# A change to a kernel

A Trainium2 kernel in raw Bass for eight cores. Each change is traced through the code before it is run; then its result is given, and at the end why.

## The inputs

From the reference program:

~~~python
kernel_name = 'mk_prb_d2_jaxref_r8_d1d3a8'
~~~

The reference program's inputs, by name, type and shape, before any split over the cores:

~~~text
L0_attn_x: float32 [4, 1024, 128]
L0_attn_WQ: float32 [128, 128]
L0_attn_WK: float32 [128, 128]
L0_attn_WO: float32 [128, 128]
L0_attn_Winv: float32 [128, 128]
L0_attn_U_b: float32 [128, 64]
L0_attn_V_b: float32 [128, 64]
L0_attn_W_b: float32 [128, 64]
L0_attn_bias_b: float32 [128]
L0_attn_U_t: float32 [128, 64]
L0_attn_V_t: float32 [128, 64]
L0_attn_W_t: float32 [128, 64]
L0_attn_X_t: float32 [128, 64]
L0_attn_bias_t: float32 [128]
L0_attn_alpha_bi: float32 []
L0_attn_alpha_tri: float32 []
L0_ffn_W1: float32 [8, 128, 512]
L0_ffn_b1: float32 [8, 512]
L0_ffn_W2: float32 [8, 256, 128]
L0_ffn_b2: float32 [8, 128]
L0_ffn_Wr: float32 [128, 8]
L0_ffn_br: float32 [8]
L1_attn_c_attn_w: float32 [128, 384]
L1_attn_c_attn_b: float32 [384]
L1_attn_c_proj_w: float32 [128, 128]
L1_attn_c_proj_b: float32 [128]
L1_ffn_w_freq_real: float32 [128, 128]
L1_ffn_w_freq_imag: float32 [128, 128]
L1_ffn_bias: float32 [128]
~~~

## The kernel

This version passes the check below. Parts that the changes do not touch are left out, as marked.

~~~python
from contextlib import ExitStack
import numpy as np
import concourse.bass as bass
from concourse import mybir
F32 = mybir.dt.float32
F32R = mybir.dt.float32r
ALU = mybir.AluOpType
ACT = mybir.ActivationFunctionType
AX = mybir.AxisListType
B, T, D, R = 4, 1024, 128, 64
E, HF = 8, 256
NH, HD = 16, 8
ST = 4
MASK = -10000.0
FAR = -1.0e38
EPS = 1e-5
N_CORES = 8
HALVES = N_CORES // B
P = 128
OWN = T // HALVES
NO = OWN // P
NG = OWN // ST
NTL = NO + 1
TOK = NTL * P
NX = NO + ST
CHUNKS = ((0, 3), (3, 5))
R_AT = (4, 2)
WARM = (23, 2)
LN2_AT = 5
QK_AT = E - 1
X2B = (6, 3)
SCALE = float(np.float32(1) / np.sqrt(np.float32(HD)))
LN1 = (slice(0, 3), slice(3, NX))
KW = 2 * NG + P
HG = 4
GH = NH // HG
KQ = 3 * HD
KM = KQ + 2
KC = TOK + NG
KO = 26
KB = 28
PARTS = ("own", "other", "local")
EARLY = dict(ident=P, Wr=E, br=E, desc=E, flag=1, nflag=1, otherm=1, low=2)
# ... lines 44 to 46 left out
def columns(pack):
    at, out = 0, {}
    for name, n in pack.items():
        out[name] = slice(at, at + n)
        at += n
    return out, at
class Chain:
    def __init__(self, eng, sem):
        self.eng, self.sem, self.n = eng, sem, 0
    def __call__(self, ins):
        self.n += 1
        ins.then_inc(self.sem, 1)
        self.eng.wait_ge(self.sem, self.n)
PAIRS = NO // 2
UNITS = HG * PAIRS
PW = 2 * P
MID = CHUNKS[0][1] * P
PIECES = [[("Q", 0, MID), ("K", 0, MID), ("K", MID, TOK), ("Q", MID, OWN)],
          [("Q", 0, MID), ("K", 0, MID), ("K", MID, TOK), ("Q", MID, OWN)],
         [("Q", 0, MID), ("K", 0, MID), ("K", MID, TOK), ("Q", MID, OWN)],
         [("K", 0, OWN), ("K", OWN, TOK), ("Q", 0, OWN)]]
MISC = "VYKMU"
MB = 6
LEAD_MB = (6, 7, 6, 7, 4, 5, 6, 7, 4, 5, 4, 7, 5, 6, 4)
AB = (0, 1, 2)
SB = (3, 4, 5)
FB = (0, 1)
OB = 7
V_SLOTS = (((2, 5),), ((5, 6), (0, 2)))
EARLY_STEPS = [("K", 0, 0), ("K", 0, 1)]
GAP_STEPS = [("V", 0, 0), ("K", 1, 0), ("K", 1, 1), ("K", 2, 0)]
def late_steps():
    steps = [("K", 0, 2), ("V", 0, 1), ("A", 0, 0), ("A", 0, 1), ("K", 0, 3), ("A", 0, 2), ("K", 1, 2), ("A", 0, 3),
             ("K", 1, 3), ("N", 0, 0), ("A", 1, 0), ("K", 2, 1), ("Y", 0, 0), ("M", 0, 0), ("A", 1, 1), ("K", 2, 3)]
    ends = [("K", 2, 2), ("K", 3, 0), ("K", 3, 1), ("K", 3, 2), ("Y", 0, 1)]
    for u in range(UNITS):
        more = u + 1 < UNITS
        steps += [("G", u, 0)]
        steps += [("A", u + 1, 2)] * more
        steps += [("G", u, 1)]
        steps += [("A", u + 1, 3)] * more
        if u:
            steps += [("P", u - 1, i) for i in range(len(PARTS))] + [("O", u - 1, 0)]
        steps += [("N", u + 1, 0)] * more
        if u + 2 < UNITS:
            steps += [("A", u + 2, 0)]
        steps += [("B", u, 0), ("L", u, 0)]
        steps += [("M", u + 1, 0)] * more
        steps += [("T", u - 1, 0)] * (u > 0)
        steps += [("B", u, 1), ("L", u, 1)]
        if u + 2 < UNITS:
            steps += [("A", u + 2, 1)]
        steps += ends[u:u + 1]
    u = UNITS - 1
    return steps + [("U", 0, 0), ("P", u, 0), ("P", u, 1), ("F", 0, 0), ("P", u, 2), ("O", u, 0), ("T", u, 0), ("U", 1, 0),
                    ("F", 1, 0)]
STEPS = late_steps()
ALL_STEPS = EARLY_STEPS + GAP_STEPS + STEPS
PIECE = {step[1:]: n for n, step in enumerate(s for s in ALL_STEPS if s[0] == "K")}
DVE_PIECE = PIECE[0, 2]
def fill_banks():
    steps = sum(kind in MISC for kind, _, _ in ALL_STEPS)
    order = LEAD_MB + (MB,) * (steps - len(LEAD_MB))
    return [(b, order[:n].count(b)) for n, b in enumerate(order)]
def score_fills():
    return {step: 2 * k for k, step in enumerate(s for s in STEPS if s[0] in "GL")}
FILLS = fill_banks()
SCORES = score_fills()
FILL_OF = {step: n for n, step in enumerate(s for s in ALL_STEPS if s[0] in MISC)}
FILLS_OF = {b: sum(f[0] == b for f in FILLS) for b in (4, 5, 6, 7)}
SLOTS = 4
class Walk:
    def run(self, do, steps):
        for step in steps:
            self.step = step
            do(self, *step)
    def fills(self):
        return FILL_OF[self.step]
    def misc(self):
        return FILLS[self.fills()][0]
    def of_bank(self):
        return FILLS[self.fills()][1]
    def piece(self):
        return PIECE[self.step[1:]]
def build(nc, a, out):
    with ExitStack() as ctx:
        def sb(name, shape, dt=F32):
            return ctx.enter_context(nc.sbuf_tensor(name, shape, dt))
        def sem(name):
            return ctx.enter_context(nc.semaphore(name))
        banks = ctx.enter_context(nc.psum_tensor("banks", [P, 8, 512], F32))
        bank = [banks[:, i, :] for i in range(8)]
# ... lines 139 to 158 left out
        KE = 6
# ... lines 160 to 167 left out
        CW = max(hi - lo for lo, hi in CHUNKS) * P
# ... lines 169 to 172 left out
        identr = sb("identr", [P, P], F32R)
        xn2, xn2T = sb("xn2", [P, NTL, D]), sb("xn2T", [P, TOK])
        xn2h, xn2l = sb("xn2h", [P, TOK], F32R), sb("xn2l", [P, TOK], F32R)
        wreph, wrepl = sb("wreph", [P, 2, NH, 32], F32R), sb("wrepl", [P, 2, NH, 32], F32R)
        wrep = w1["wrep"].rearrange("p (k h e) -> p k h e", k=2, h=NH)
        bqs, bl, lowq = sb("bqs", [P, HG]), sb("bl", [P, 2, HG]), sb("lowq", [P, 1])
        aT, G = sb("aT", [P, 2, D]), sb("G", [P, D])
# ... lines 180 to 216 left out
        bb_ready, g_ps, g_sb = sem("bb_ready"), sem("g_ps"), sem("g_sb")
# ... lines 218 to 223 left out
        xn2_ready, xn2_ps, xn2T_ready, xn2l_ready = sem("xn2_ready"), sem("xn2_ps"), sem("xn2T_ready"), sem("xn2l_ready")
        wreph_ready, wrepl_ready, identr_ready = sem("wreph_ready"), sem("wrepl_ready"), sem("identr_ready")
# ... lines 226 to 236 left out
        def sub(c, t):
            return slice((t - CHUNKS[c][0]) * P, (t - CHUNKS[c][0] + 1) * P)
        def strided(lo, hi):
            return slice(TOK + lo // ST, TOK + min(hi, OWN) // ST)
        def every(lo, hi):
            return slice(ST - 1, min(hi, OWN) - lo, ST)
        def converted(piece):
            if piece == DVE_PIECE:
                return k0_ready, 1
            return qk_ready, piece + (piece < DVE_PIECE)
        def last_keys(g):
            return max(PIECE[g, m] for m, v in enumerate(PIECES[g]) if v[0] == "K")
        def values_of(tile, h):
            lo = (tile * NH + h) * (HD + 1)
            return vall[:, lo:lo + 32]
        def pair(p):
            return slice(p * PW, (p + 1) * PW)
        def misc_full(eng, wk):
            eng.wait_ge(m_ps, wk.fills() + 1)
        @block.sync
        def _(sp):
            sp.dma_start(x[:, LN1[0], :], a["x"][:, LN1[0], :]).then_inc(x_in, 16)
            sp.dma_start(x[:, LN1[1], :], a["x"][:, LN1[1], :]).then_inc(xo_in, 16)
            for e in range(E):
                sp.dma_start(experts[:, e, :], a["experts"][e]).then_inc(expert_in[e], 16)
                if e == 1:
                    sp.dma_start(pack0[:, 0:B1], a["pack0"][:, 0:B1]).then_inc(pack0_in, 16)
                if e == 3:
                    sp.dma_start(rcount[:, :], a["rcount"]).then_inc(rcount_in, 16)
            sp.dma_start(pack1[:, :], a["pack1"]).then_inc(pack1_in, 16)
            for i in range(2):
                sp.wait_ge(out_ready, i + 1)
                sp.dma_start(out[:, 2 * i:2 * i + 2, :], x[:, 2 * i:2 * i + 2, :]).then_inc(out_done, 16)
            sp.wait_ge(out_done, 2 * 16)
        @block.scalar
        def _(act):
            S = nc.scalar
# ... lines 274 to 277 left out
            def xn2_out(c):
                act.wait_ge(xn2_ps, c + 1)
                S.activation(xn2h[:, cols[c]], bank[X2B[c]][:, 0:width[c]], ACT.Copy).then_inc(xn2h_ready, 1)
            def xn2T_out(c):
                act.wait_ge(xn2l_ready, c + 1)
                S.activation(xn2T[:, cols[c]], bank[X2B[c]][:, 0:width[c]], ACT.Copy).then_inc(xn2T_ready, 1)
            def high(e):
                act.wait_ge(expert_in[e], 16)
                S.activation(W1h[e], experts[:, e, 0:2 * HF], ACT.Copy).then_inc(w1h_ready, 1)
            def xT_out(c):
                act.wait_ge(xl_ready, c + 1)
                S.activation(xnT[:, cols[c]], bank[6 + c][:, 0:width[c]], ACT.Copy).then_inc(xT_ready, 1)
            def xh_out(c):
                act.wait_ge(xT_ps, c + 1)
                S.activation(xh[:, cols[c]], bank[6 + c][:, 0:width[c]], ACT.Copy).then_inc(xh_ready, 1)
            def layer1(wk, kind, g, i):
                if kind == "K":
                    misc_full(act, wk)
                    side, lo, hi = PIECES[g][i]
                    piece, n = wk.piece(), hi - lo
                    if piece >= SLOTS:
                        act.wait_ge(*converted(piece - SLOTS))
                    act.wait_ge(identr_ready, 4)
                    o = bank[wk.misc()][:, 0:n]
                    if piece == DVE_PIECE:
# ... lines 303 to 308 left out
                    S.activation(hp[piece % SLOTS][:, 0:n], o, ACT.Identity, scale=(lowq[:, :], e_["low"][:, 1:2])[k],
                                 bias=bl[:, k, g:g + 1]).then_inc(hp_ready if piece == DVE_PIECE else m_used[wk.misc()], 1)
                elif kind == "V":
                    misc_full(act, wk)
# ... lines 313 to 321 left out
                elif kind in "GL":
                    for m in range(2):
                        f, r = SCORES[wk.step] + m, 2 * i + m
                        act.wait_ge(s_ps, f + 1)
                        if g >= 2:
                            act.wait_ge(p_used, len(PARTS) * (g - 1))
                        n, at = (2 * PW, 2 * r * PW) if kind == "G" else (PW, (2 * GH + r) * PW)
                        S.activation(pT[:, g % 2, at:at + n], bank[SB[f % 3]][:, 0:n], ACT.Exp).then_inc(p_ready, 1)
                elif kind == "O":
                    act.wait_ge(p_used, len(PARTS) * (g + 1))
                    if g >= 2:
                        act.wait_ge(t_used, g - 1)
# ... lines 334 to 344 left out
            def weights_out():
                act.wait_ge(pack0_in, 16)
                S.activation(bb[:, 0:1], w["bias_b"], ACT.Identity, scale=w["al_bi"], bias=w["bias_b"]).then_inc(bb_ready, 1)
                act.wait_ge(set1_ps, 1)
                S.activation(w["vb"][:, R:2 * R], bank[4][:, 0:R], ACT.Copy)
                S.activation(w["wb"][:, R:2 * R], bank[4][:, R:2 * R], ACT.Copy)
                S.activation(woT[:, :], bank[4][:, 2 * R:2 * R + D], ACT.Copy).then_inc(set1_sb, 1)
                act.wait_ge(bb_ready, 1)
                S.activation(bb[:, 1:2], w["bias_t"], ACT.Identity, scale=w["al_tri"], bias=bb[:, 0:1]).then_inc(bb_ready, 1)
            def others():
                act.wait_ge(ln_ready, 2)
                for t in range(NTL, NX):
                    S.activation(xst[:, t, :], x[:, t, :], ACT.Identity, scale=ln[:, 5, t:t + 1],
                                 bias=ln[:, 6, t:t + 1]).then_inc(xno_ready, 1)
                act.wait_ge(early_in, 16)
                S.activation(identr[:, :], ident, ACT.Copy).then_inc(identr_ready, 1)
            def folded():
                act.wait_ge(set2_ps, 1)
                S.activation(L[:, :], bank[6][:, 0:6 * R], ACT.Copy)
                S.activation(Lh[:, 0:6 * R], bank[6][:, 0:6 * R], ACT.Copy)
                S.activation(Lh[:, 6 * R:7 * R], w["xt"], ACT.Copy)
                S.activation(UB[:, :], bank[6][:, 6 * R:6 * R + D], ACT.Identity, scale=w["al_rows"])
                S.activation(UT, bank[7][0:R, 0:D], ACT.Identity, scale=w["al_tri"][0:R, :])
                S.activation(b2a[0:1, :], bank[7][0:1, D:2 * D], ACT.Copy).then_inc(set2_sb, 1)
            def z_high(c):
                act.wait_ge(z_ready, 2 * c + 1)
                S.activation(zh[:, cols[c]], z[:, cols[c]], ACT.Copy).then_inc(zh_ready, 1)
            def half_difference():
                act.wait_ge(dif_ready, 1)
                S.activation(gs[:, 3, :], gs[:, 2, :], ACT.Tanh, scale=0.5).then_inc(tanh_ready, 1)
            def routing_out():
                act.wait_ge(small_in, 2 * 16)
                act.wait_ge(w9_ps, 1)
                S.activation(w9T[:, 0:512], bank[6][R:R + E + 1, :], ACT.Copy)
                S.activation(w9T[:, 512:TOK], bank[6][R + 32:R + 32 + E + 1, 0:P], ACT.Copy).then_inc(w9T_ready, 1)
            for c in range(2):
                n = width[c]
                for e in range(E):
# ... lines 383 to 416 left out
                    if c == 0 and e == E - 1:
                        act.wait_ge(pack1_in, 16)
                        S.activation(wreph[:, :, :, :], wrep, ACT.Copy).then_inc(wreph_ready, 1)
                        act.wait_ge(mask_ready, 1)
                        S.activation(mloc_r[:, :], mloc[:, :], ACT.Copy).then_inc(identr_ready, 1)
                        S.activation(lowq[:, :], e_["low"][:, 0:1], ACT.Copy, scale=SCALE)
                        S.activation(bl[:, 1, :], w1["bqk"][:, HG:2 * HG], ACT.Identity, scale=e_["low"][:, 1:2])
                        S.activation(bqs[:, :], w1["bqk"][:, 0:HG], ACT.Copy, scale=SCALE).then_inc(identr_ready, 1)
                        act.wait_ge(identr_ready, 3)
                        S.activation(bl[:, 0, :], bqs[:, :], ACT.Identity, scale=e_["low"][:, 0:1]).then_inc(identr_ready, 1)
                    if c == 1 and e == 1:
                        act.wait_ge(rank_ps, 1)
# ... lines 429 to 434 left out
                        S.activation(bvT[:, :], bank[7][:, 0:P], ACT.Copy).then_inc(rows_ready, 1)
                    if c == 1 and e == LN2_AT:
                        xn2_out(0)
                    if c == 1 and e == LN2_AT + 1:
                        xn2T_out(0)
                        act.wait_ge(shift_ps, 1)
                        S.activation(shift[:, :], bank[7][:, 0:D], ACT.Copy).then_inc(shift_sb, 1)
                    if c == 1 and e == QK_AT:
                        wk.run(layer1, EARLY_STEPS)
            S.activation(ln[:, 4, 0:1], ones[:, 0:1], ACT.Exp)
            wk.run(layer1, GAP_STEPS[0:2])
            act.wait_ge(g_ps, 1)
            S.activation(aT[:, :, :], bank[0][:, 0:2 * D].rearrange("p (k n) -> p k n", k=2), ACT.Copy,
                         scale=1.0 / D).then_inc(g_sb, 1)
            xn2_out(1)
            wk.run(layer1, GAP_STEPS[2:3] + STEPS[0:1])
            xn2T_out(1)
            act.wait_ge(g_ps, 2)
            S.activation(G[:, :], bank[1][:, 0:D], ACT.Copy).then_inc(g_sb, 1)
            wk.run(layer1, GAP_STEPS[3:] + STEPS[1:])
        @block.gpsimd
        def _(pool):
            G_ = nc.gpsimd
            link = Chain(pool, g_chain)
            link(G_.memset(power[:, :], -0.5))
            G_.memset(qm[:, :, :].bitcast(F32), 0.0).then_inc(warm_ready, 1)
            G_.memset(ones[:, :], 1.0)
            G_.memset(w9[:, :, 0:1], 1.0).then_inc(g_const, 1)
            def root(t, turn):
                pool.wait_ge(var_ready, turn)
                G_.tensor_tensor(ln[:, 2, t], ln[:, 1, t], power[:, t], ALU.pow).then_inc(root_ready, 1)
            def low(e):
                pool.wait_ge(w1h_ready, e + 1)
                G_.tensor_tensor(W1l[e], experts[:, e, 0:2 * HF], W1h[e].bitcast(F32),
                                 ALU.subtract).then_inc(w1l_ready, 1)
# ... lines 470 to 472 left out
            low(2)
            pool.wait_ge(xn_ready, 2)
            pool.wait_ge(xno_ready, ST - 1)
            G_.tensor_tensor(gsum[:, 0, :], xst[:, NO, :], xst[:, NO + 1, :], ALU.add)
            link(G_.tensor_tensor(gsum[:, 1, :], xst[:, NO + 2, :], xst[:, NO + 3, :], ALU.add))
            G_.tensor_tensor(gsum[:, 2, :], gsum[:, 0, :], gsum[:, 1, :], ALU.add).then_inc(gsum_ready, 1)
            low(3)
            low(4)
            pool.wait_ge(set2_sb, 1)
            G_.tensor_tensor(Ll[:, 0:6 * R], L[:, :], Lh[:, 0:6 * R].bitcast(F32), ALU.subtract)
            G_.tensor_tensor(Ll[:, 6 * R:7 * R], w["xt"], Lh[:, 6 * R:7 * R].bitcast(F32), ALU.subtract).then_inc(Ll_ready, 1)
            def z_low(c):
                pool.wait_ge(zh_ready, c + 1)
                G_.tensor_tensor(zl[:, cols[c]], z[:, cols[c]], zh[:, cols[c]].bitcast(F32), ALU.subtract).then_inc(zl_ready, 1)
            z_low(0)
# ... lines 488 to 491 left out
            def masks_transposed():
                G_.memset(rank[:, :], 0.0)
                G_.memset(pick[:, :, :], 0.0)
                link(G_.memset(mloc[:, :], 0.0))
                pool.wait_ge(early_in, 16)
                for k in range(2):
                    rows = pick[:, k, :].rearrange("p (r e) -> p r e", r=GH)
# ... lines 499 to 512 left out
            def clear():
                link(G_.memset(nm[:, :, :, :, :].bitcast(F32), 0.0))
                link(G_.memset(nm[:, :, :, :, KO].rearrange("p k t r -> p (k t) r").bitcast(F32), 1.0))
                for half in range(2):
                    for t in range(2):
                        last = G_.memset(nm[64 * half:64 * half + 64, :, t, :, KB + 2 * t + half].bitcast(F32), 1.0)
                    link(last)
                G_.memset(vall[:, (2 + NO) * NH * (HD + 1):], 0.0)
                G_.memset(vaug[:, 0:2, :, HD:HD + 1], 1.0)
                pool.wait_ge(twice_ready, 2)
                link(G_.tensor_copy(vaug[:, 2:, :, HD], twice[:, 1:2].unsqueeze(2).broadcast_to([P, NO, NH])))
                pool.sem_inc(mask_ready, 1)
            def masks_clear():
                link(G_.memset(mask1[:, :, :], 0.0))
            def masks_global():
                G_.affine_select(out=mask1[:, :, NG:2 * NG], in_=mask1[:, :, NG:2 * NG], compare_op=ALU.is_ge, fill=MASK,
                                 base=-(ST - 1), pattern=[[P, NO], [-ST, NG]], channel_multiplier=1)
                pool.wait_ge(early_in, 16)
                G_.tensor_tensor(mask1[:, :, 0:NG], ones[:, 0:NO * NG].rearrange("p (t k) -> p t k", t=NO),
                                 e_["otherm"].unsqueeze(2).broadcast_to([P, NO, NG]), ALU.mult)
            def masks_local():
                link(G_.affine_select(out=mask1[:, :, 2 * NG:KW], in_=mask1[:, :, 2 * NG:KW], compare_op=ALU.is_ge,
                                      fill=MASK, base=0, pattern=[[0, NO], [-1, P]], channel_multiplier=1))
                for lo, other in ((0, 64), (64, 0)):
                    last = G_.memset(mask1[lo:lo + 64, :, 2 * NG + other:2 * NG + other + 64], FAR)
                link(last)
                pool.sem_inc(mask_ready, 1)
            def weights_low():
                pool.wait_ge(wreph_ready, 1)
                G_.tensor_tensor(wrepl[:, :, :, :], wrep, wreph[:, :, :, :].bitcast(F32),
                                 ALU.subtract).then_inc(wrepl_ready, 1)
# ... lines 544 to 549 left out
            root(slice(*CHUNKS[0]), 3)
            def layer1(wk, kind, g, i):
                if kind == "K":
                    side, lo, hi = PIECES[g][i]
                    piece, n = wk.piece(), hi - lo
                    if piece == DVE_PIECE:
                        pool.wait_ge(k0_ready, 1)
                    else:
                        halves = kt[piece % SLOTS][:, 0:n], hp[piece % SLOTS][:, 0:n]
                        pool.wait_ge(m_used[wk.misc()], wk.of_bank() + 1)
                        if side == "K" and lo < OWN:
                            at = every(lo, hi)
                            G_.tensor_tensor(ks[g][:, strided(lo, hi)], halves[0][:, at], halves[1][:, at].bitcast(F32),
                                             ALU.subtract)
                        dst = qs[:, g, lo:hi] if side == "Q" else ks[g][:, lo:hi]
                        G_.tensor_tensor(dst, halves[0], halves[1].bitcast(F32), ALU.subtract).then_inc(qk_ready, 1)
                    if piece == last_keys(g):
                        pool.wait_ge(*converted(piece))
                        pool.wait_ge(rows_ready, 1)
                        G_.tensor_tensor(km[:, g, :, :], ks[g][:, OWN:KC].bitcast(F32).unsqueeze(1).broadcast_to([P, 2, PW]),
                                         marks[:, :, :], ALU.add).then_inc(km_ready, 1)
                elif kind == "Y" and i == 1:
                    pool.wait_ge(shift_sb, 1)
                    pool.wait_ge(m_used[wk.misc()], wk.of_bank() + 1)
                    G_.tensor_tensor(x[:, 0:NO, :], x[:, 0:NO, :], shift[:, :].unsqueeze(1).broadcast_to([P, NO, D]),
                                     ALU.add).then_inc(shifted, 1)
            wk = Walk()
            wk.run(layer1, EARLY_STEPS)
            root(slice(*CHUNKS[1]), 4)
            wk.run(layer1, GAP_STEPS + STEPS)
        @block.vector
        def _(dve):
            link = Chain(dve, d_chain)
            V = nc.vector
            def variance(t):
                for k in range(t.start, t.stop):
                    last = V.bn_aggr(moments[:, k, :], stats[:, k, :])
                link(last)
                V.tensor_scalar(ln[:, 1, t], moments[:, t, 1], EPS, None, ALU.add).then_inc(var_ready, 1)
            def inverse_sd(t, turn):
                mean = moments[:, t, 0]
                var, r, s0, rstd, nmr = (ln[:, k, t] for k in (1, 2, 3, 5, 6))
                dve.wait_ge(root_ready, turn)
                link(V.tensor_tensor(s0, r, r, ALU.mult))
                link(V.scalar_tensor_tensor(out=s0, in0=s0, scalar=-0.5, in1=var, op0=ALU.mult, op1=ALU.mult))
                link(V.scalar_tensor_tensor(out=rstd, in0=s0, scalar=1.5, in1=r, op0=ALU.add, op1=ALU.mult))
                if turn == 2:
                    link(V.scalar_tensor_tensor(out=nmr, in0=mean, scalar=-1.0, in1=rstd, op0=ALU.mult, op1=ALU.mult))
            def normalise(dst, t):
                return V.tensor_scalar(dst[:, t, :], x[:, t, :], moments[:, t, 0:1], ln[:, 5, t:t + 1],
                                       ALU.subtract, ALU.mult)
            def statistics(lo, hi):
                for t in range(lo, hi):
                    last = V.bn_stats(stats[:, t, :], x[:, t, :])
                return last
            def normalise1(c):
                inverse_sd(LN1[c], c + 1)
                dve.sem_inc(ln_ready, 1)
                for t in range(*CHUNKS[c]):
                    last = normalise(xst, t)
                last.then_inc(xn_ready, 1)
            def x_low(c):
                dve.wait_ge(xh_ready, c + 1)
                V.tensor_tensor(xl[:, cols[c]], bank[6 + c][:, 0:width[c]], xh[:, cols[c]].bitcast(F32),
                                ALU.subtract).then_inc(xl_ready, 1)
# ... lines 615 to 626 left out
            def best_one():
                dve.wait_ge(lg_ps, 2)
                dve.wait_ge(early_in, 16)
                link(V.tensor_tensor(lg[:, :, :], bank[5][:, 3 * D:3 * D + NTL * E].rearrange("p (t e) -> p t e", t=NTL),
                                     e_["br"].unsqueeze(1).broadcast_to(wide), ALU.add))
                dve.sem_inc(lg_used, 1)
                top(lg[:, :, :], gt[:, 0, :, :], gs[:, 0, :], gs[:, 3, :])
            def second_best():
                link(V.scalar_tensor_tensor(out=gt[:, 1, :, :], in0=gt[:, 0, :, :], scalar=-3.0e38, in1=lg[:, :, :],
                                            op0=ALU.mult, op1=ALU.add))
                top(gt[:, 1, :, :], gt[:, 2, :, :], gs[:, 1, :], gs[:, 3, :])
                V.tensor_tensor(gs[:, 2, :], gs[:, 1, :], gs[:, 0, :], ALU.subtract).then_inc(dif_ready, 1)
            wide = [P, NTL, E]
            def top(logits, hot, best, tmp):
                link(V.tensor_reduce(best, logits, AX.X, ALU.max))
                link(V.tensor_tensor(hot, logits, best.unsqueeze(2).broadcast_to(wide), ALU.is_equal))
                link(V.tensor_tensor(hot, hot, e_["desc"].unsqueeze(1).broadcast_to(wide), ALU.mult))
                link(V.tensor_reduce(tmp, hot, AX.X, ALU.max))
                link(V.tensor_tensor(hot, hot, tmp.unsqueeze(2).broadcast_to(wide), ALU.is_equal))
            def running_sums():
                dve.wait_ge(g_const, 1)
                for c in range(2):
                    lo, hi = cols[c].start, min(cols[c].stop, OWN)
                    dve.wait_ge(xT_ready, c + 1)
                    link(V.tensor_tensor_scan(zs[:, lo:hi], ones[:, lo:hi], xnT[:, lo:hi], zs[:, lo - 1:lo] if lo else 0.0,
                                              ALU.mult, ALU.add))
                V.tensor_tensor(carry[:, 1:2], zs[:, OWN - 1:OWN], e_["nflag"], ALU.mult)
            def others_sums():
                dve.wait_ge(gT_ps, 1)
                link(V.tensor_tensor_scan(zs[:, OWN:TOK], ones[:, 0:NG], bank[7][:, 3 * D:4 * D], 0.0, ALU.mult, ALU.add))
                link(V.tensor_tensor(carry[:, 0:1], zs[:, TOK - 1:TOK], e_["flag"], ALU.mult))
            def running_means():
                dve.wait_ge(rcount_in, 16)
                for k, part in ((0, slice(0, MID)), (0, slice(MID, OWN)), (1, slice(OWN, TOK))):
                    V.scalar_tensor_tensor(out=z[:, part], in0=zs[:, part], scalar=carry[:, k:k + 1], in1=rcount[:, part],
                                           op0=ALU.add, op1=ALU.mult).then_inc(z_ready, 1)
            def routing():
                dve.wait_ge(tanh_ready, 1)
                V.tensor_scalar(gs[:, 0, :], gs[:, 3, :], -0.5, 0.5, ALU.mult, ALU.add)
                link(V.tensor_scalar(gs[:, 1, :], gs[:, 3, :], 0.5, 0.5, ALU.mult, ALU.add))
                V.tensor_tensor(gt[:, 0, :, :], gt[:, 0, :, :], gs[:, 0, :].unsqueeze(2).broadcast_to(wide), ALU.mult)
                link(V.tensor_tensor(gt[:, 2, :, :], gt[:, 2, :, :], gs[:, 1, :].unsqueeze(2).broadcast_to(wide), ALU.mult))
                V.tensor_tensor(w9[:, :, 1:E + 1], gt[:, 0, :, :], gt[:, 2, :, :], ALU.add).then_inc(w9_ready, 1)
            def statistics2(c, lo, hi):
                dve.wait_ge(y_used, c * E + E)
                return statistics(lo, hi)
            def normalise2(c):
                for t in range(*CHUNKS[c]):
                    last = normalise(xn2, t)
                last.then_inc(xn2_ready, 1)
            def tokens_low(c):
                dve.wait_ge(xn2h_ready, c + 1)
                V.tensor_tensor(xn2l[:, cols[c]], bank[X2B[c]][:, 0:width[c]], xn2h[:, cols[c]].bitcast(F32),
                                ALU.subtract).then_inc(xn2l_ready, 1)
            def weigh(c, e):
                k = c * E + e
                dve.wait_ge(w9_ready, 1)
                dve.wait_ge(y_ps, k + 1)
                if k:
                    dve.wait_ge(y_used, k)
                for t in range(*CHUNKS[c]):
                    last = V.scalar_tensor_tensor(out=x[:, t, :], in0=bank[4 + e % 2][:, sub(c, t)],
                                                  scalar=w9[:, t, e + 1:e + 2], in1=x[:, t, :],
                                                  op0=ALU.mult, op1=ALU.add)
                last.then_inc(y_used, 1)
# ... lines 692 to 752 left out
            weigh(1, E - 1)
            def layer1(wk, kind, g, i):
                if kind == "K" and wk.piece() == DVE_PIECE:
                    side, lo, hi = PIECES[g][i]
# ... lines 757 to 815 left out
            wk = Walk()
            wk.run(layer1, EARLY_STEPS)
            link(statistics2(1, *CHUNKS[1]))
            variance(slice(*CHUNKS[1]))
            inverse_sd(slice(*CHUNKS[1]), 4)
            normalise2(1)
            tokens_low(1)
            wk.run(layer1, STEPS)
        @block.tensor
        def _(pe):
            def mm(o, l, r_, first=True, last=True, **k):
                return pe.matmul(o, l, r_, start=first, stop=last, **k)
            cos, sin, nsin = (w1["dft"][:, k * D:(k + 1) * D] for k in range(3))
            real, imag = (w1["wf"][:, k * D:(k + 1) * D] for k in range(2))
            def transposes1(c):
                pe.wait_ge(xn_ready, c + 1)
                for t in range(*CHUNKS[c]):
                    last = pe.transpose(bank[6 + c][:, sub(c, t)], xst[:, t, :], ident)
                last.then_inc(xT_ps, 1)
            def warm_up(n):
                for _ in range(n):
                    mm(bank[3], qm[:, 0, 0:P], qm[:, :, :])
            pe.wait_ge(warm_ready, 1)
            warm_up(WARM[0])
            pe.wait_ge(early_in, 16)
            transposes1(0)
            warm_up(WARM[1])
            def inverses():
                pe.wait_ge(pack0_in, 16)
                mm(bank[4][:, 0:R], w["Winv"], w["wb"][:, 0:R])
                mm(bank[4][:, R:2 * R], w["Winv"], w["vb"][:, 0:R])
                pe.transpose(bank[4][:, 2 * R:2 * R + D], w["WO"], ident).then_inc(set1_ps, 1)
            def logits(c):
                pe.wait_ge(xT_ready, c + 1)
                for t in range(*CHUNKS[c]):
                    last = mm(bank[5][:, 3 * D + t * E:3 * D + (t + 1) * E], xnT[:, t * P:(t + 1) * P], e_["Wr"])
                last.then_inc(lg_ps, 1)
            def folded():
                pe.wait_ge(xl_ready, 2)
                pe.wait_ge(set1_sb, 1)
                pe.wait_ge(bb_ready, 2)
                mm(bank[6][:, 0:3 * R], w["WQ"], w["vb"])
                mm(bank[6][:, 3 * R:6 * R], w["WK"], w["wb"])
                mm(bank[6][:, 6 * R:6 * R + D], w["ub"], woT[:, :])
                mm(bank[7][0:R, 0:D], w["ut"], woT[:, :])
                mm(bank[7][0:1, D:2 * D], bb[:, 1:2], woT[:, :]).then_inc(set2_ps, 1)
            def others_sum():
                pe.wait_ge(gsum_ready, 1)
                pe.wait_ge(set2_sb, 1)
                pe.transpose(bank[7][:, 3 * D:4 * D], gsum[:, 2, :], ident).then_inc(gT_ps, 1)
            def hidden(c, e):
                n = width[c]
                pe.wait_ge(*((w1l1_ready, 1) if e == 1 else (w1l_ready, e + 1 - (e > 1))))
                for j in range(2):
                    u = c * 2 * E + 2 * e + j
                    if u >= 2:
                        pe.wait_ge(h_used, u - 1)
                    for half in range(2):
                        o, hcols = bank[2 * (u % 2) + half][:, 0:n], slice(half * HF + j * P, half * HF + (j + 1) * P)
                        mm(o, W1h[e][:, hcols], xh[:, cols[c]], True, False)
                        mm(o, W1l[e][:, hcols], xh[:, cols[c]], False, False)
                    pe.wait_ge(xl_ready, c + 1)
# ... lines 878 to 883 left out
            def down(c, e):
                lo, hi = CHUNKS[c]
                pe.wait_ge(h_used, c * 2 * E + 2 * e + 2)
                if c * E + e >= 2:
                    pe.wait_ge(y_used, c * E + e - 1)
                for t in range(lo, hi):
                    for j in range(2):
                        last = mm(bank[4 + e % 2][:, sub(c, t)], actT[:, e % 2, j, sub(c, t)],
                                  experts[:, e, 2 * HF + j * D:2 * HF + (j + 1) * D], j == 0, j == 1)
                last.then_inc(y_ps, 1)
            def transposes2(c):
                pe.wait_ge(xn2_ready, c + 1)
                if c == 0:
                    pe.wait_ge(r_act, 4)
                for t in range(*CHUNKS[c]):
                    last = pe.transpose(bank[X2B[c]][:, sub(c, t)], xn2[:, t, :], ident)
                last.then_inc(xn2_ps, 1)
            def layer1(wk, kind, g, i):
                heads, p = g // PAIRS, g % PAIRS
                tiles = [slice(k * P, (k + 1) * P) for k in range(NO)]
                if kind in MISC:
                    if wk.of_bank():
                        pe.wait_ge(m_used[wk.misc()], wk.of_bank())
                    elif wk.misc() in SB:
                        pe.wait_ge(y_used, 2 * E)
                    o = bank[wk.misc()]
                if kind == "K":
                    side, lo, hi = PIECES[g][i]
                    k, n = "QK".index(side), hi - lo
                    wh, wl = (v[:, k, GH * g:GH * (g + 1), :].rearrange("p h e -> p (h e)") for v in (wreph, wrepl))
                    chunk = 1 if hi <= 3 * P else 2
                    pe.wait_ge(xn2h_ready, chunk)
                    mm(o[:, 0:n], wh, xn2h[:, lo:hi], True, False)
                    mm(o[:, 0:n], wl, xn2h[:, lo:hi], False, False)
                    pe.wait_ge(xn2l_ready, chunk)
                    mm(o[:, 0:n], wh, xn2l[:, lo:hi], False, True).then_inc(m_ps, 1)
                elif kind == "V":
                    pe.wait_ge(xn2T_ready, i + 1)
                    rows = [xn2T[:, s] for s in tiles]
                    rows = rows[0:3] if i == 0 else [rows[3], xn2T[:, ST - 1:OWN:ST], xn2T[:, OWN:TOK]]
                    for k, row in enumerate(rows):
                        last = mm(o[:, tiles[k]], row, w1["wv"])
                    last.then_inc(m_ps, 1)
                    values.append((m_used[wk.misc()], wk.of_bank() + 1))
                elif kind == "A":
                    n = 4 * g + i
                    if n % (4 * PAIRS) == 0:
                        for m, (side, lo, hi) in enumerate(PIECES[heads]):
                            if side == "K":
                                pe.wait_ge(*converted(PIECE[heads, m]))
                    tile = 2 * p + i // 2
                    for m, (side, lo, hi) in enumerate(PIECES[heads]):
                        if i % 2 == 0 and side == "Q" and lo <= tile * P < hi:
                            pe.wait_ge(*converted(PIECE[heads, m]))
                    if n == 0:
                        pe.wait_ge(g_sb, 2)
                    if n:
                        pe.wait_ge(a_used, 2 * n - 1)
                    for k, (keys, at) in enumerate(((slice(OWN, KC), slice(0, 2 * NG)), (tiles[tile], slice(2 * NG, KW)))):
                        for m in range(2):
                            r = 2 * (i % 2) + m
                            rows = slice(32 * r, 32 * r + 32)
                            last = mm(bank[AB[(2 * n + m) % 3]][:, at], qs[rows, heads, tiles[tile]], ks[heads][rows, keys],
                                      k == 0, k == 1, skip_group_check=True)
                    last.then_inc(a_ps, 1)
                elif kind == "M":
                    pe.wait_ge(n_ready, g + 1)
                    for t in range(2):
                        last = mm(o[:, tiles[t]], nm[:, g % 2, t, :, :].rearrange("p r e -> p (r e)"), identr[:, :])
                    last.then_inc(m_ps, 1)
                elif kind in "GB":
                    f = SCORES["G" if kind == "G" else "L", g, i]
                    if f == 0:
                        pe.wait_ge(xn2T_ready, 2)
                        for b in SB[1:]:
                            pe.wait_ge(m_used[b], FILLS_OF[b])
                    else:
                        pe.wait_ge(p_ready, f - 1)
                    two = [bank[SB[(f + m) % 3]] for m in range(2)]
                    if kind == "B":
                        for m in range(2):
                            mm(two[m][:, 0:PW].rearrange("p (t k) -> p t k", t=2), identr[:, :],
                               mloc_r[:, :].unsqueeze(1).broadcast_to([P, 2, P]), True, False, skip_group_check=True)
                    else:
                        pe.wait_ge(qm_ready, g + 1)
                        pe.wait_ge(km_ready, heads + 1)
                        for k in (1, 0):
                            for m in range(2):
                                rows = slice(32 * (2 * i + m), 32 * (2 * i + m) + 32)
                                last = mm(two[m][:, (1 - k) * PW:(2 - k) * PW], km[rows, heads, p, k * NG:(k + 1) * NG],
                                          qm[rows, g % 2, :], k == 1, k == 0, skip_group_check=True)
                                if k == 0:
                                    last.then_inc(s_ps, 1)
                elif kind == "L":
                    f = SCORES[wk.step]
                    for t in range(2):
                        for m in range(2):
                            rows = slice(32 * (2 * i + m), 32 * (2 * i + m) + 32)
                            last = mm(bank[SB[(f + m) % 3]][:, tiles[t]], ks[heads][rows, tiles[2 * p + t]],
                                      qm[rows, g % 2, tiles[t]], False, t == 1, skip_group_check=True)
                            if t == 1:
                                last.then_inc(s_ps, 1)
                elif kind == "P":
                    local = PARTS[i] == "local"
                    pe.wait_ge(p_ready, SCORES["L" if local else "G", g, 1] + 2)
                    if g == 0 and i == 0:
                        pe.wait_ge(m_used[OB], FILLS_OF[OB])
                        for v in values:
                            pe.wait_ge(*v)
                    if i == 0 and g:
                        pe.wait_ge(on_ready, g)
                        pe.wait_ge(t_used, g)
                    for t in range(2 if local else 1):
                        for r in range(GH):
                            rows, h = slice(32 * r, 32 * r + 32), GH * heads + r
# ... lines 999 to 1012 left out
                elif kind == "Y":
                    lo, hi = CHUNKS[0] if i == 0 else (CHUNKS[1][0], NO)
                    if i == 0:
                        pe.wait_ge(g_sb, 2)
                    pe.wait_ge(xn2T_ready, i + 1)
                    for t in range(lo, hi):
# ... lines 1019 to 1032 left out
            def project(o, at, high, low):
                mm(o, Lh[:, at:at + 2 * R], high, True, False)
                mm(o, Ll[:, at:at + 2 * R], high, False, False)
                mm(o, Lh[:, at:at + 2 * R], low, False, True).then_inc(r_ps, 1)
            values, turned, wk = [], {}, Walk()
            for c, (lo, hi) in enumerate(CHUNKS):
                n, xc, zc = width[c], (xh[:, cols[c]], xl[:, cols[c]]), (zh[:, cols[c]], zl[:, cols[c]])
                pe.wait_ge(xh_ready, c + 1)
                for e in range(E):
# ... lines 1042 to 1069 left out
                    if e == R_AT[c] + 2:
# ... lines 1071 to 1073 left out
                        for t in range(lo, hi):
                            s = sub(c, t)
                            mm(bank[7][:, s], sB[:, s], UB[:, :], True, False)
                            last = mm(bank[7][:, s], triw[:, t * P:(t + 1) * P], UTb[:, :], False, True)
                        last.then_inc(r_ps, 1)
                    if c == 1 and e == QK_AT:
# ... lines 1080 to 1082 left out
                        pe.wait_ge(shift_sb, 1)
                        wk.run(layer1, EARLY_STEPS)
                    if c == 0 and e == 1:
                        pe.wait_ge(set1_sb, 1)
# ... lines 1087 to 1089 left out
                    if e or c:
                        down(*((c, e - 1) if e else (0, E - 1)))
                    if c == 1 and e == 0:
                        pe.wait_ge(pack1_in, 16)
                        pe.wait_ge(rank_ready, 1)
                        pe.wait_ge(w9T_ready, 1)
                        pe.wait_ge(r_dve, 4)
                        mm(bank[6][:, 0:P + 1], pick[:, 0, :], rank[:, :])
                        mm(bank[6][:, PW:PW + P], pick[:, 1, :], rank[:, 0:P])
                        pe.transpose(bank[7][:, 0:P], w1["bv"], ident).then_inc(rank_ps, 1)
                    if c == 1 and e == LN2_AT:
                        pe.wait_ge(r_dve, 8)
                        mm(bank[7][:, 0:D], ones[0:2, 0:P], bias2[:, 0:D], True, False)
                        mm(bank[7][:, 0:D], bvT[:, :], w1["cproj"], False, True).then_inc(shift_ps, 1)
                    if c == 1 and e == LN2_AT:
                        transposes2(0)
            def fold_frequencies():
                mm(bank[0][:, 0:D], real, cos, True, False)
                mm(bank[0][:, 0:D], imag, sin, False, True)
                mm(bank[0][:, D:2 * D], imag, cos, True, False)
                mm(bank[0][:, D:2 * D], real, nsin, False, True).then_inc(g_ps, 1)
            def unfold_frequencies():
                pe.wait_ge(g_sb, 1)
                mm(bank[1][:, 0:D], aT[:, 0, :], cos, True, False)
                mm(bank[1][:, 0:D], aT[:, 1, :], nsin, False, True).then_inc(g_ps, 1)
            down(1, E - 1)
            wk.run(layer1, GAP_STEPS[0:2])
            fold_frequencies()
            wk.run(layer1, GAP_STEPS[2:])
            unfold_frequencies()
            transposes2(1)
            pe.wait_ge(identr_ready, 3)
            wk.run(layer1, STEPS)
def constants(half):
    k = np.arange(P)
    low = np.zeros((P, 2))
    low[:, 0] = k % 32 // HD == 2
    low[:, 1] = k % 32 // HD == 1
    angle = 2.0 * np.pi * ((k[:, None] * k[None, :]) % D) / D
    own = 1.0 / (half * OWN + np.arange(1, OWN + 1))
    other = 1.0 / ((1 - half) * OWN + ST * np.arange(1, NG + 1))
    made = dict(ident=np.eye(P), desc=np.tile(np.arange(E, 0, -1), (P, 1)), flag=np.full((P, 1), half),
                nflag=np.full((P, 1), 1 - half), otherm=np.full((P, 1), 0.0 if half else MASK), low=low,
                dft=np.concatenate([np.cos(angle), np.sin(angle), -np.sin(angle)], 1),
                rcount=np.tile(np.concatenate([own, other]), (P, 1)))
    return {n: np.ascontiguousarray(v, np.float32) for n, v in made.items()}
def spread(v):
    v = v.reshape(v.shape[:-1] + (NH, HD))
    hole = np.zeros(v.shape[:-1] + (32 - KQ,), np.float32)
    return np.concatenate([v, v, v, hole], -1)
def kernel(**inputs):
# ... lines 1141 to 1147 left out
    def rows(v, n=1):
        return np.broadcast_to(np.asarray(v).reshape(1, -1), (P, np.asarray(v).size))
    def join(pack, parts):
        got = [np.asarray(parts[n], np.float32).reshape(P, -1) for n in pack]
        assert [g.shape[1] for g in got] == list(pack.values())
        return np.ascontiguousarray(np.concatenate(got, 1))
# ... lines 1154 to 1167 left out
    bias2 = np.stack([np.tile(l1["c_proj_b"], 2), np.tile(sp["bias"], 2)])
# ... lines 1169 to 1181 left out
    args = {n[:-5]: nc.dram_tensor(n, v.shape, mybir.dt.from_np(v.dtype), kind="ExternalInput").ap()
            for n, v in maps[0].items()}
    out = nc.dram_tensor("out_dram", (P, NO, D), F32, kind="ExternalOutput").ap()
# ... lines 1185 to 1192 left out
~~~

## The check

Each version is built for the chip and then run in the instruction-level simulator with its race detector on. The run must end, and the outputs must be finite and agree with the reference within bounds. A version can fail by a data race, a semaphore race, a deadlock, NaN or inf, wrong values, a read of memory that it has not written, or a refusal by the build. The simulator fills memory that was never written with NaN and refuses most reads of bytes that still belong to an earlier tile. The race detector takes semaphore waits and drains, with what follows from them, as order. Queue order serves between TensorE's matmuls and transposes, except in the row-tile case below; on another engine it does not order a compute instruction's write after an earlier compute instruction's read, whatever the distance. It also counts as data races, when nothing orders them, two engines on one PSUM bank and 32-partition quadrant, reads included; two matmuls from different row tiles of one tiling mode into one bank and quadrant; and two Pool instructions in which different Q7 cores both read or both write the same 16 partitions, the cores being counted from each operand's start partition. A wait on an engine's compute instruction covers its earlier compute instructions. Most reads of SBUF or PSUM bytes last written under another tensor's name are refused, padding included.

## Change 1, to the kernel above

~~~diff
--- before.py
+++ after.py
@@ -26,6 +26,7 @@
 CHUNKS = ((0, 3), (3, 5))
 R_AT = (4, 2)
 WARM = (23, 2)
+BUSY = (4, 2, 4, 1)
 LN2_AT = 5
 QK_AT = E - 1
 X2B = (6, 3)
@@ -67,7 +68,7 @@
          [("K", 0, OWN), ("K", OWN, TOK), ("Q", 0, OWN)]]
 MISC = "VYKMU"
 MB = 6
-LEAD_MB = (6, 7, 6, 7, 4, 5, 6, 7, 4, 5, 4, 7, 5, 6, 4)
+LEAD_MB = (6, 7, 6, 7, 4, 5, 6, 7, 4, 5, 4, 6, 7, 6)
 AB = (0, 1, 2)
 SB = (3, 4, 5)
 FB = (0, 1)
@@ -76,17 +77,18 @@
 EARLY_STEPS = [("K", 0, 0), ("K", 0, 1)]
 GAP_STEPS = [("V", 0, 0), ("K", 1, 0), ("K", 1, 1), ("K", 2, 0)]
 def late_steps():
-    steps = [("K", 0, 2), ("V", 0, 1), ("A", 0, 0), ("A", 0, 1), ("K", 0, 3), ("A", 0, 2), ("K", 1, 2), ("A", 0, 3),
-             ("K", 1, 3), ("N", 0, 0), ("A", 1, 0), ("K", 2, 1), ("Y", 0, 0), ("M", 0, 0), ("A", 1, 1), ("K", 2, 3)]
-    ends = [("K", 2, 2), ("K", 3, 0), ("K", 3, 1), ("K", 3, 2), ("Y", 0, 1)]
+    steps = [("K", 0, 2), ("A", 0, 0), ("A", 0, 1), ("V", 0, 1), ("A", 0, 2), ("K", 0, 3), ("A", 0, 3), ("K", 1, 2),
+             ("N", 0, 0), ("A", 1, 0), ("K", 1, 3), ("M", 0, 0), ("K", 2, 1), ("A", 1, 1), ("Y", 0, 0)]
+    ends = [[("K", 2, 2), ("K", 2, 3)], [("K", 3, 0)], [("K", 3, 1)], [("K", 3, 2)], [("Y", 0, 1)]]
     for u in range(UNITS):
         more = u + 1 < UNITS
         steps += [("G", u, 0)]
         steps += [("A", u + 1, 2)] * more
+        steps += [("P", u - 1, 0)] * (u > 0)
         steps += [("G", u, 1)]
         steps += [("A", u + 1, 3)] * more
         if u:
-            steps += [("P", u - 1, i) for i in range(len(PARTS))] + [("O", u - 1, 0)]
+            steps += [("P", u - 1, 1), ("P", u - 1, 2), ("O", u - 1, 0)]
         steps += [("N", u + 1, 0)] * more
         if u + 2 < UNITS:
             steps += [("A", u + 2, 0)]
@@ -96,7 +98,7 @@
         steps += [("B", u, 1), ("L", u, 1)]
         if u + 2 < UNITS:
             steps += [("A", u + 2, 1)]
-        steps += ends[u:u + 1]
+        steps += ends[u] if u < len(ends) else []
     u = UNITS - 1
     return steps + [("U", 0, 0), ("P", u, 0), ("P", u, 1), ("F", 0, 0), ("P", u, 2), ("O", u, 0), ("T", u, 0), ("U", 1, 0),
                     ("F", 1, 0)]
@@ -444,14 +446,14 @@
             S.activation(ln[:, 4, 0:1], ones[:, 0:1], ACT.Exp)
             wk.run(layer1, GAP_STEPS[0:2])
             act.wait_ge(g_ps, 1)
-            S.activation(aT[:, :, :], bank[0][:, 0:2 * D].rearrange("p (k n) -> p k n", k=2), ACT.Copy,
+            S.activation(aT[:, :, :], bank[2][:, 0:2 * D].rearrange("p (k n) -> p k n", k=2), ACT.Copy,
                          scale=1.0 / D).then_inc(g_sb, 1)
             xn2_out(1)
-            wk.run(layer1, GAP_STEPS[2:3] + STEPS[0:1])
+            wk.run(layer1, STEPS[0:1])
             xn2T_out(1)
             act.wait_ge(g_ps, 2)
-            S.activation(G[:, :], bank[1][:, 0:D], ACT.Copy).then_inc(g_sb, 1)
-            wk.run(layer1, GAP_STEPS[3:] + STEPS[1:])
+            S.activation(G[:, :], bank[2][:, 2 * D:3 * D], ACT.Copy).then_inc(g_sb, 1)
+            wk.run(layer1, GAP_STEPS[2:] + STEPS[1:])
         @block.gpsimd
         def _(pool):
             G_ = nc.gpsimd
@@ -576,6 +578,7 @@
             wk = Walk()
             wk.run(layer1, EARLY_STEPS)
             root(slice(*CHUNKS[1]), 4)
+            pool.wait_ge(xn2_ready, 2)
             wk.run(layer1, GAP_STEPS + STEPS)
         @block.vector
         def _(dve):
@@ -840,6 +843,9 @@
             pe.wait_ge(early_in, 16)
             transposes1(0)
             warm_up(WARM[1])
+            def busy(n, b):
+                for _ in range(n):
+                    mm(bank[b], identr[:, :], wreph[:, 0, :, :].rearrange("p h e -> p (h e)"))
             def inverses():
                 pe.wait_ge(pack0_in, 16)
                 mm(bank[4][:, 0:R], w["Winv"], w["wb"][:, 0:R])
@@ -935,10 +941,12 @@
                     for m, (side, lo, hi) in enumerate(PIECES[heads]):
                         if i % 2 == 0 and side == "Q" and lo <= tile * P < hi:
                             pe.wait_ge(*converted(PIECE[heads, m]))
-                    if n == 0:
+                    if n == 1:
                         pe.wait_ge(g_sb, 2)
                     if n:
                         pe.wait_ge(a_used, 2 * n - 1)
+                    if 0 < n < 6:
+                        busy(BUSY[3], AB[2 * n % 3])
                     for k, (keys, at) in enumerate(((slice(OWN, KC), slice(0, 2 * NG)), (tiles[tile], slice(2 * NG, KW)))):
                         for m in range(2):
                             r = 2 * (i % 2) + m
@@ -965,6 +973,9 @@
                             mm(two[m][:, 0:PW].rearrange("p (t k) -> p t k", t=2), identr[:, :],
                                mloc_r[:, :].unsqueeze(1).broadcast_to([P, 2, P]), True, False, skip_group_check=True)
                     else:
+                        if i == 0:
+                            for m in range(2):
+                                busy(BUSY[3], SB[(f + m) % 3])
                         pe.wait_ge(qm_ready, g + 1)
                         pe.wait_ge(km_ready, heads + 1)
                         for k in (1, 0):
@@ -1104,22 +1115,26 @@
                     if c == 1 and e == LN2_AT:
                         transposes2(0)
             def fold_frequencies():
-                mm(bank[0][:, 0:D], real, cos, True, False)
-                mm(bank[0][:, 0:D], imag, sin, False, True)
-                mm(bank[0][:, D:2 * D], imag, cos, True, False)
-                mm(bank[0][:, D:2 * D], real, nsin, False, True).then_inc(g_ps, 1)
+                mm(bank[2][:, 0:D], real, cos, True, False)
+                mm(bank[2][:, 0:D], imag, sin, False, True)
+                mm(bank[2][:, D:2 * D], imag, cos, True, False)
+                mm(bank[2][:, D:2 * D], real, nsin, False, True).then_inc(g_ps, 1)
             def unfold_frequencies():
                 pe.wait_ge(g_sb, 1)
-                mm(bank[1][:, 0:D], aT[:, 0, :], cos, True, False)
-                mm(bank[1][:, 0:D], aT[:, 1, :], nsin, False, True).then_inc(g_ps, 1)
+                mm(bank[2][:, 2 * D:3 * D], aT[:, 0, :], cos, True, False)
+                mm(bank[2][:, 2 * D:3 * D], aT[:, 1, :], nsin, False, True).then_inc(g_ps, 1)
             down(1, E - 1)
             wk.run(layer1, GAP_STEPS[0:2])
             fold_frequencies()
             wk.run(layer1, GAP_STEPS[2:])
             unfold_frequencies()
+            pe.wait_ge(identr_ready, 3)
+            busy(BUSY[0], 1)
             transposes2(1)
-            pe.wait_ge(identr_ready, 3)
-            wk.run(layer1, STEPS)
+            busy(BUSY[1], 1)
+            wk.run(layer1, STEPS[0:1])
+            busy(BUSY[2], 1)
+            wk.run(layer1, STEPS[1:])
 def constants(half):
     k = np.arange(P)
     low = np.zeros((P, 2))
~~~

### Trace

1. The diff, hunk by hunk.
 - `BUSY = (4, 2, 4, 1)` is added.
 - `LEAD_MB` shrinks to 14 entries, which moves misc fills among PSUM banks 4 to 7.
 - `late_steps` reorders the lead steps. `("K",2,3)` goes into `ends[0]`, and `("P",u-1,0)` comes before `("G",u,1)`. `ends` becomes a list of lists.
 - ACT reads `aT` from bank 2 columns 0:256 and `G` from bank 2 columns 256:384. It runs `K 0 2` before `K 1 1` and `K 2 0`.
 - Pool gains `pool.wait_ge(xn2_ready, 2)`.
 - PE gains `busy`, a full-bank dummy matmul. The `g_sb` wait moves from `n == 0` to `n == 1`. Busy calls enter the A and G steps.
 - The fold and unfold matmuls move to bank 2. The `identr_ready` 3 wait moves up, and busy calls into bank 1 are added.

2. Fill table. The misc order is K00:6, K01:7, V00:6, K10:7, K11:4, K20:5, K02:6, V01:7, K03:4, K12:5, K13:4, M00:6, K21:7, Y00:6, then all 6. So `FILLS_OF` is 3 for bank 4, 2 for bank 5 and 4 for bank 7. All fills of banks 4 and 5 come before `G 0 0`, and all fills of bank 7 come before `P 0 0`. P's wait `m_used[OB], FILLS_OF[OB]` therefore asks for 4, which K21 supplies. No misc fill lands in 4, 5 or 7 after scores or outputs take those banks.

3. K pieces. The numbering is K00=0, K01=1, K10=2, K11=3, K20=4, K02=5, K03=6, K12=7, K13=8, K21=9, K22=10, K23=11, K30=12, K31=13, K32=14. `DVE_PIECE` is 5. The last key pieces are 5, 7, 10 and 13, rising with g, so `km_ready` still counts in group order.

4. Can ACT's new order, piece 5 before 3 and 4, overwrite a slot? Piece 5 uses slot 1 and waits for `converted(1)`, which is `qk_ready` 2. Pool raises that in `EARLY_STEPS`, before its new wait. Piece 3 uses slot 3 for the first time. Piece 4 uses slot 0 and waits for `qk_ready` 1. Piece 9 reuses slot 1 after `k0_ready` 1. ACT also covers every step once: `GAP_STEPS[0:2]`, `STEPS[0:1]`, `GAP_STEPS[2:]`, `STEPS[1:]`. The slots are safe.

5. Does that order make a cycle?
 - PE fills K11 (bank 4) and K20 (bank 5) after `y_used` 16, then unfolds after `g_sb` 1. ACT reaches `aT` after V00 and K10, without needing K11.
 - PE then does `transposes2(1)`, ACT `xn2_out(1)`, DVE `tokens_low(1)`. PE's K02 needs `m_used[6]` 2 (K00, V00), `xn2h_ready` 2 and `xn2l_ready` 2.
 - ACT's K02 waits for `m_ps` 7, which that fill raises. Then come `xn2T_out(1)`, `G` (`g_ps` 2, already issued), K11 and K20.
 - PE's K03 needs `m_used[4]` 1, which K11 supplies. The chain advances.

6. Can Pool's new wait block? `xn2_ready` 2 comes from DVE's `normalise2(1)`, which needs `root_ready` 4. Pool issues `root(slice(*CHUNKS[1]), 4)` on the line before the wait. DVE's shown lines between those points ask nothing of the later Pool steps. It only delays Pool.

7. Is bank 2 free when `fold_frequencies` writes it? `hidden` used banks 0 to 3, and `down(1, E - 1)` waits `h_used` 32, the last unit, before the fold. Unfold writes columns 256:384 only after `g_sb` 1, so ACT's read of `aT` is over. Its start flag clears the bank's bits, not the data, as the Trainium skill's PSUM page states, and both earlier groups are finished. A with n=0 uses banks 0 and 1. n=1 uses banks 2 and 0 and waits `g_sb` 2, so G has been read first. The moved wait matches the moved bank.

8. Are `busy` operands legal and written? `identr` is [128,128] F32R. `wreph[:, 0, :, :]` flattens to 16*32 = 512 F32R columns, and the output is one bank of 512 fp32. `wreph` was written by ACT before `xn2_out(0)`, and PE has waited `xn2h_ready` 1 for K00; a later instruction of the same engine covers it. The `identr_ready` 3 wait stands before the first busy. This closes both reads.

9. Busy into bank 1: three groups (4, 2, 4) run before A n=0. All readers of `hidden`'s bank 1 were covered by `h_used` 32, and G no longer goes there. No other engine appears on bank 1 until A's result is read after `a_ps`.

10. Busy in A, for n=1..5, goes into bank `2*n%3`: 2, 1, 0, 2, 1. That is the bank of m=0, whose previous use is fill 2n-3. The preceding wait `a_used` 2n-1 covers fills through 2n-2. For n=1 bank 2 was G, closed in step 7. A's first matmul on each bank has start true, so the dummy values and set bits are discarded. The full-height dummy and 32-row matmuls are different tiling modes; the B then L pair has that same form, full rows into a bank and then row tiles, so queue order serves.

11. Busy in G comes after the waits for both banks. At f=0 the banks are 3 and 4: `xn2T_ready` 2 ends ACT's and DVE's reads of bank 3, and `m_used[4]` 3 ends K13's. At f=8 the banks are 5 and 3, and `p_ready` 7 covers fills 0 to 6, including fills 5 and 6. The `k == 1` matmul starts afresh, and `k == 0` fills columns whose bits it cleared.

12. Does moving `P u-1 0` ahead stall? It needs `p_ready` up to G(u-1,1), `on_ready` u-1 and `t_used` u-1. Those belong to unit u-2, whose P, O and T stand in iteration u-1. For u=1 it needs `m_used[7]` 4 and the V fills, (6,2) and (7,3), all earlier. ACT's G(u,·) needs only `p_used` 3(u-1). In the loop, the open output sum is crossed only by G in banks 3 to 5 and A in 0 to 2. The body of P is partly left out, lines 999 to 1012.

13. Score keys and queries: A(4,0), in iteration 2, needs pieces 9, 10 and the query piece 4. A(5,2) needs piece 11, now filled at the end of iteration 0. A(6,0), in iteration 4, needs 12, 13 and 14, filled in iterations 1 to 3. Each source precedes its use.

14. Bank 6 now takes M00 then Y00: M00 waits `m_used[6]` 3, raised by K00, V00 and K02 (DVE's increment for K02 is in a left-out line), and Y00 waits 4. Steps keep one order on every engine for these kinds. M00 depends on N after A(0,3). The DVE body is left out, so its increments cannot be read. K22 and K23 in succession each wait for the previous fill's consumer, ACT or DVE.

15. The riskiest new access is the busy and A writes over bank 2 while ACT reads G; `if n == 1: pe.wait_ge(g_sb, 2)` precedes both and closes it. Every other new write found its wait, and no cycle appeared. A pass is the forecast, with residual doubt over left-out consumers.

Verdict before the run: it passes the check (chance of passing: 82 in 100).

### Result

The version passed the check. It also gave the right result on a Trainium2 chip.

## Why change 1 passed

A near version deadlocked:

~~~text
DeadlockException: Deadlock detected!
simulate(): machine quiescent with 28 timeline(s) still parked — deadlock:
  core 0 I-1065: parked on SemWait { wait: SyncWait { sync_type: semaphore, id: 189, ant_name: Some("a_ps"), wait_mode: sem_ge_imm, wait_value: Some(7), wait_reg: None }, receive_overhead_ns: 7 }
  core 0 I-1899: parked on SemWait { wait: SyncWait { sync_type: semaphore, id: 179, ant_name: Some("m_used4"), wait_mode: sem_ge_imm, wait_value: Some(4), wait_reg: None }, receive_overhead_ns: 12 }
[cut]
~~~

From that version to this one:

~~~diff
--- before.py
+++ after.py
@@ -69,5 +69,5 @@
 MISC = "VYKMU"
 MB = 6
-LEAD_MB = (6, 7, 6, 7, 4, 5, 6, 7, 4, 5, 4, 7, 5, 6, 4)
+LEAD_MB = (6, 7, 6, 7, 4, 5, 6, 7, 4, 5, 4, 6, 7, 6)
 AB = (0, 1, 2)
 SB = (3, 4, 5)
@@ -80,5 +80,5 @@
     steps = [("K", 0, 2), ("A", 0, 0), ("A", 0, 1), ("V", 0, 1), ("A", 0, 2), ("K", 0, 3), ("A", 0, 3), ("K", 1, 2),
              ("N", 0, 0), ("A", 1, 0), ("K", 1, 3), ("M", 0, 0), ("K", 2, 1), ("A", 1, 1), ("Y", 0, 0)]
-    ends = [("K", 2, 3), ("K", 2, 2), ("K", 3, 0), ("K", 3, 1), ("K", 3, 2), ("Y", 0, 1)]
+    ends = [[("K", 2, 2), ("K", 2, 3)], [("K", 3, 0)], [("K", 3, 1)], [("K", 3, 2)], [("Y", 0, 1)]]
     for u in range(UNITS):
         more = u + 1 < UNITS
@@ -99,5 +99,5 @@
         if u + 2 < UNITS:
             steps += [("A", u + 2, 1)]
-        steps += ends[u:u + 1]
+        steps += ends[u] if u < len(ends) else []
     u = UNITS - 1
     return steps + [("U", 0, 0), ("P", u, 0), ("P", u, 1), ("F", 0, 0), ("P", u, 2), ("O", u, 0), ("T", u, 0), ("U", 1, 0),
~~~

The weak place is the bank table, because `fill_banks` assigns banks by position while `late_steps` reorders the steps. For f == 0, `pe.wait_ge(m_used[b], FILLS_OF[b])` asks for every misc fill that bank 4 or 5 ever gets, so all of them must precede `("G", 0, 0)` on TensorE.

The new order has 14 misc steps before it, ending in `("Y", 0, 0)`, and the new `LEAD_MB` has 14 entries. Bank 4 gets the fills K11, K03 and K13, so the wait is for 3.

The near version has the same step order as far as `("M", 1, 0)`, with the 15-entry tuple; its different `ends` come only after that. Its fifteenth misc step is `("M", 1, 0)`, which stands after `("G", 0, 0)`, and its entry is 4. `FILLS_OF[4]` becomes 4 and TensorE waits for a fill that it issues later. That matches I-1899, parked on `m_used4` at 4. I-1065, parked on `a_ps` at 7, is likely the reader of `("A", 1, 2)` (n = 6), which stands just behind that G step.

In the kernel before the change the fifteenth misc step was `("K", 2, 3)`, ahead of `("G", 0, 0)`. The deciding rule comes from the code: an engine's in-order wait cannot be met by a count that depends on its own later instruction.

The trace in hindsight. The forecast was right. Step 2 decided it: it recounted `FILLS_OF` as 3, 2 and 4 and placed the fills of banks 4 and 5 before `G 0 0`. The near version breaks exactly there. Step 15 named bank 2 as riskiest; the `g_sb` wait does close that.



The pass settles the doubts about the left-out parts: the DVE increments in step 14, and the body of P in step 12. Those two rested partly on unseen lines.

To carry over. When steps are reordered under a position-indexed bank table, recount which step each entry falls on, and check that every fill counted by a total such as `FILLS_OF` is issued before the wait for that total on the same engine.
